# A change to a kernel

A Trainium2 kernel in raw Bass. Each change is traced through the code before it is run; then its result is given, and at the end why.

## The inputs

The reference program's inputs, by name, type and shape:

~~~text
x: float32 [32, 112, 512]
ctx_2048: float32 [32, 375, 512]
mask_Bx1xSxS2_ff0: float32 [32, 1, 112, 375]
L0_xattn_Wq: float32 [512, 512]
L0_xattn_bq: float32 [512]
L0_xattn_Wk: float32 [512, 128]
L0_xattn_bk: float32 [128]
L0_xattn_Wv: float32 [512, 128]
L0_xattn_bv: float32 [128]
L0_xattn_Wo: float32 [512, 512]
L0_xattn_bo: float32 [512]
L0_xattn_gamma: float32 [512]
L0_xattn_beta: float32 [512]
L1_xattn_Wq: float32 [512, 512]
L1_xattn_bq: float32 [512]
L1_xattn_Wk: float32 [512, 128]
L1_xattn_bk: float32 [128]
L1_xattn_Wv: float32 [512, 128]
L1_xattn_bv: float32 [128]
L1_xattn_Wo: float32 [512, 512]
L1_xattn_bo: float32 [512]
L1_xattn_gamma: float32 [512]
L1_xattn_beta: float32 [512]
~~~

## The kernel

This version passes the check below. Parts that the changes do not touch are left out, as marked.

~~~python
import concourse.bass as bass
from concourse import mybir
from contextlib import ExitStack
F32 = mybir.dt.float32
BF16 = mybir.dt.bfloat16
U32 = mybir.dt.uint32
I32 = mybir.dt.int32
ALU = mybir.AluOpType
ACT = mybir.ActivationFunctionType
AX_X = mybir.AxisListType.X
B, S, S2, D = 32, 112, 375, 512
NH, NKV, HD = 32, 8, 16
NG = NH // NKV
LAYERS = 2
PAR = 2
P = 128
DC = D // P
KC = 3
KCS = S2 // KC
GL = NG * S
SCALE = float(HD) ** -0.5
EPS = 1e-6
LOWEST = -3.0e38
UNITS = LAYERS * B // PAR
PER = B // PAR
TERMS = [(0, 0), (0, 1), (1, 0), (1, 1), (0, 2), (2, 0)]
NT = len(TERMS)
KT = NT * HD
PARTS = 3
KM = KT + PARTS
MLOADS = 4
MROW = B * S * S2 // (MLOADS * KCS)
BLOADS = 4
BROW = B * S * S2 // (BLOADS * P)
assert MROW * MLOADS * KCS == B * S * S2 == BROW * BLOADS * P
# ... lines 36 to 46 stand in the diff
    post = i - 1 + p
    proj = i + 1
    stored = i - 1
    return main, ahead, post, proj, stored
def exists(p, i):
    return tuple(0 <= n < UNITS for n in units(p, i))
def layers(p, i):
    return tuple(0 if n < PER else 1 for n in units(p, i))
def starts_layer(p, i):
    return isinstance(i, int) and (p, i) == (0, PER - 1)
def first_values(p, i):
    return isinstance(i, int) and (p, i) == (1, -1)
def first_outputs(p, i):
    return isinstance(i, int) and (p, i) == (1, 0)
def need(eng, sem, value):
    if isinstance(value, int) and value <= 0:
        return
    eng.wait_ge(sem, value)
# ... lines 65 to 67 left out
def cross_attention_two_layers(nc, xT_d, x_d, ctxT_d, mask_d, mflat_d, W, out):
    y_d = nc.dram_tensor("y_mid", (B, S, D), F32, kind="Internal").ap()
    yT_d = nc.dram_tensor("yT_mid", (B, P, DC * S), F32, kind="Internal").ap()
    mbits_d = mflat_d.rearrange("n p m -> (n p m)").rearrange("(n p m) -> n p m", n=BLOADS, p=P)
    with ExitStack() as ctx:
        def sb(name, shape, dt=F32):
            return ctx.enter_context(nc.sbuf_tensor(name, shape, dt))
        def ps(name, shape, dt=F32):
            return ctx.enter_context(nc.psum_tensor(name, shape, dt))
        def sem(name):
            return ctx.enter_context(nc.semaphore(name))
        def two(make, name, *a):
            return [make(f"{name}{n}", *a) for n in range(2)]
        wq = two(sb, "wq", [P, DC, NG, P])
        wk = two(sb, "wk", [P, DC, P])
        wv = two(sb, "wv", [P, DC, P])
        wo = two(sb, "wo", [P, NG, D])
        bq = two(sb, "bq", [P, NG])
        bqs = two(sb, "bqs", [P, NG])
        bk = two(sb, "bk", [P, 1])
        bv = two(sb, "bv", [KCS, P])
        bo = two(sb, "bo", [S, D])
        gamma = two(sb, "gamma", [S, D])
        beta = two(sb, "beta", [S, D])
        ident = sb("ident", [P, P])
        ident4 = sb("ident4", [S, NG, S])
        negident = sb("negident", [S, S], BF16)
        neghalf = sb("neghalf", [S, 1])
        zero = sb("zero", [S, 1])
        pause = sb("pause", [S, 1])
        warm = sb("warm", [1, 1])
        mcols = sb("mcols", [P, BLOADS])
        mcol = sb("mcol", [P, 1])
# ... lines 101 to 110 stand in the diff
        kr = sb("kr", [P, S2])
        kp = two(sb, "kp", [P, PARTS, S2], BF16)
        qs = two(sb, "qs", [P, NKV, GL], BF16)
        ks = two(sb, "ks", [P, NKV, S2], BF16)
        vs = two(sb, "vs", [KCS, KC, NKV, HD, 2])
        scratch = sb("scratch", [S, 2, S2])
# ... lines 117 to 121 left out
        probs = sb("probs", [P, PIECES, 2, GL])
        mbits = probs[:, :, :, :].rearrange("p a b c -> p (a b c)").bitcast(U32)
        oraw = [sb(f"oraw{h}", [P, GL]) for h in range(2)]
        oc = sb("oc", [P, GL])
        osum = sb("osum", [P, GL])
        orec = sb("orec", [P, GL])
        on = sb("on", [P, GL])
        res = sb("res", [S, D])
# ... lines 130 to 132 left out
        veps = sb("veps", [S, 1])
        rstd = sb("rstd", [S, 1])
        zg = sb("zg", [S, D])
        y = two(sb, "y", [S, D])
        yT = sb("yT", [P, DC, S])
        sc = [ps(f"sc{h}", [P, 512]) for h in range(2)]
        ms = [ps(f"ms{h}", [P, 2, 512]) for h in range(2)]
        pv = ps("pv", [P, 512])
        job = ps("job", [P, 512])
# ... lines 142 to 150 left out
        flag_col = sem("flag_col")
        flag_row = sem("flag_row")
        flag_ok = sem("flag_ok")
        ctx_in = two(sem, "ctx_in")
        mask_in = two(sem, "mask_in")
        xT_in = two(sem, "xT_in")
# ... lines 157 to 168 stand in the diff
        k_p3 = two(sem, "k_p3")
        q_p1 = two(sem, "q_p1")
        q_r = two(sem, "q_r")
        q_p2 = two(sem, "q_p2")
        q_p3 = two(sem, "q_p3")
        v_ready = two(sem, "v_ready")
        yT_ready = two(sem, "yT_ready")
        stack = [two(sem, f"stack{p}") for p in range(2)]
# ... lines 177 to 189 left out
        on_ready = two(sem, "on_ready")
        res_ready = two(sem, "res_ready")
        o_evac = two(sem, "o_evac")
        ln = two(sem, "ln")
        rs_ready = two(sem, "rs_ready")
# ... lines 195 to 197 left out
        yT_out = two(sem, "yT_out")
# ... lines 199 to 201 left out
        def _(sp):
            def count(value):
                return value if isinstance(value, int) else sp.snap(value)
            def batch(p, n, layer):
                return count(2 * n + p - B * layer)
            def load_ctx(p, n, layer):
                b, before = batch(p, n, layer), count(n)
                need(sp, v_ps[p], before)
                need(sp, k_ps[p], before)
                sp.dma_start(ctxT[p][:, :, :].rearrange("p a b -> p (a b)"), ctxT_d[b]).then_inc(ctx_in[p], 16)
            def load_mask(p, n, layer):
                b, before = batch(p, n, layer), count(2 * PIECES * n)
# ... lines 214 to 225 stand in the diff
                sp.wait_ge(sc_ps[p], half)
                need(sp, res_ready[p], before)
                need(sp, y_out[p], stored)
                src = x_d if layer == 0 else y_d
                sp.dma_start(xin[p][:, :], src[b]).then_inc(x_in[p], 16)
            def store_y(p, n, layer):
                b, made = batch(p, n, layer), count(n + 1)
                sp.wait_ge(y_ready[p], made)
                dst = y_d if layer == 0 else out
                sp.dma_start(dst[b], y[p][:, :]).then_inc(y_out[p], 16)
            def store_yT(p, n):
                b, made = batch(p, n, 0), count(n + 1)
                sp.wait_ge(yT_ready[p], made)
                sp.dma_start(yT_d[b], yT[:, :, :].rearrange("p a b -> p (a b)")).then_inc(yT_out[p], 16)
            def stack_terms(p, h, dst, src, which, of=range(PARTS)):
                for t, parts in enumerate(TERMS):
                    if parts[which] not in of:
                        continue
                    sp.dma_start(dst[HD * t:HD * t + HD, 4 * h:4 * h + 4, :].rearrange("d g n -> d (g n)"),
                                 src[64 * h:64 * h + 64, parts[which], :]).then_inc(stack[p][h], 16)
            def max_rows(p, h, value):
                sp.wait_ge(mt_evac[p], value)
                sp.dma_start(qs[p][KT:KM, 4 * h:4 * h + 4, :].rearrange("p g n -> p (g n)"), mT[:, :])\
                  .then_inc(m_rows[p][h], 16)
            def outputs(p, h, value):
                sp.wait_ge(pv_evac[p][h], value)
                sp.dma_start(osum[64 * h:64 * h + 64, :], oraw[h][1::2, :]).then_inc(sum_in[p], 16)
                sp.dma_start(oc[64 * h:64 * h + 64, :], oraw[h][0::2, :]).then_inc(o_in[p], 16)
            def slot(p, i, has, lay):
                main, ahead, post, proj, stored = units(p, i)
                m_ok, a_ok, p_ok, j_ok, s_ok = has
                o = 1 - p
                more = not isinstance(ahead, int) or 0 <= ahead + 1 < UNITS
                if j_ok:
                    keys, queries = count(proj + 1), count(2 * proj + 2)
                if m_ok:
                    outs = count(main + 1)
                    if p_ok:
                        weighted = count(2 * post + 2)
                if a_ok:
                    load_mask(o, ahead, lay[1])
                    stack_terms(o, 1, ks[o], kp[o], 1)
                if p_ok:
                    outputs(o, 1, count(post + 1))
                if a_ok:
# ... lines 271 to 302 stand in the diff
                    load_wk(1, w_in[1])
                    load_wq(1, w_in[1])
                    load_wv(1, w_in[1])
                    load_wo(1, w_in[1])
            def load_row(dst, L, key, landed):
                n = dst[L].shape[0]
                sp.dma_start(dst[L][:, :], W[L][key].to_broadcast([n, dst[L].shape[1]])).then_inc(landed, 16)
            def load_wk(L, landed):
                sp.dma_start(wk[L][:, :, :].rearrange("p a b -> p (a b)"), W[L]["Wk"]).then_inc(landed, 16)
                sp.dma_start(bk[L][:, :], W[L]["bk"]).then_inc(landed, 16)
            def load_wq(L, landed):
                sp.dma_start(wq[L][:, :, :, :].rearrange("p a b c -> p (a b c)"), W[L]["Wq"]).then_inc(landed, 16)
                sp.dma_start(bq[L][:, :], W[L]["bq"]).then_inc(landed, 16)
            def load_wv(L, landed):
                sp.dma_start(wv[L][:, :, :].rearrange("p a b -> p (a b)"), W[L]["Wv"]).then_inc(landed, 16)
                load_row(bv, L, "bv", landed)
            def load_wo(L, landed):
                sp.dma_start(wo[L][:, :, :].rearrange("p a b -> p (a b)"), W[L]["Wo"]).then_inc(landed, 16)
                load_row(bo, L, "bo", landed)
                load_row(gamma, L, "gamma", landed)
                load_row(beta, L, "beta", landed)
            load_wk(0, w_k)
# ... lines 325 to 335 stand in the diff
                sp.wait_ge(y_out[p], 16 * UNITS)
        @block.gpsimd
        def _(pool):
            nc.gpsimd.memset(ident[:, :], 0.0).then_inc(ids, 1)
            nc.gpsimd.memset(ident4[:, :, :], 0.0).then_inc(ids, 1)
            nc.gpsimd.memset(negident[:, :], 0.0).then_inc(ids, 1)
            nc.gpsimd.memset(zero[:, :], 0.0).then_inc(ids, 1)
            nc.gpsimd.memset(neghalf[:, :], -0.5).then_inc(ids, 1)
# ... lines 344 to 347 left out
            nc.gpsimd.affine_select(out=ident4[:, :, :], in_=ident4[:, :, :], compare_op=ALU.not_equal, fill=1.0,
                                    base=0, pattern=[[0, NG], [-1, S]], channel_multiplier=1).then_inc(idd, 1)
            nc.gpsimd.affine_select(out=negident[:, :], in_=negident[:, :], compare_op=ALU.not_equal, fill=-1.0,
                                    base=0, pattern=[[-1, S]], channel_multiplier=1).then_inc(idd, 1)
            def slot(p, i, has, lay):
                main, ahead, post, proj, stored = units(p, i)
                m_ok, a_ok, p_ok, j_ok, s_ok = has
# ... lines 355 to 359 left out
                def max_parts(u, h, n, before):
                    cols = mx[u][:, HH * h:HH * h + HH]
                    done = 4 * (2 * n + h)
                    pool.wait_ge(max_done[u], PAIRS * n + PAIRS // 2 * (h + 1))
                    if before is not None:
                        pool.wait_ge(mt_ps[before[0]], before[1])
                    nc.gpsimd.tensor_tensor(mp[:, 0, :], cols, zero[:, :].to_broadcast([S, HH]), ALU.add).then_inc(m_part[u], 1)
                    pool.wait_ge(m_part[u], done + 1)
                    nc.gpsimd.tensor_tensor(mr[:, :], cols, mp[:, 0, :], ALU.subtract).then_inc(m_part[u], 1)
                    pool.wait_ge(m_part[u], done + 2)
                    nc.gpsimd.tensor_tensor(mp[:, 1, :], mr[:, :], zero[:, :].to_broadcast([S, HH]), ALU.add).then_inc(m_part[u], 1)
                    pool.wait_ge(m_part[u], done + 3)
                    nc.gpsimd.tensor_tensor(mp[:, 2, :], mr[:, :], mp[:, 1, :], ALU.subtract)\
                      .then_inc(m_part[u], 1)
                def weighted(h):
                    cols = slice(GL // 2 * h, GL // 2 * (h + 1))
                    if h == 0:
# ... lines 377 to 415 stand in the diff
            def slot(p, i, has, lay):
                main, ahead, post, proj, stored = units(p, i)
                m_ok, a_ok, p_ok, j_ok, s_ok = has
                o = 1 - p
                if starts_layer(p, i):
                    act.wait_ge(w_in[1], 16 * NW[1])
                    act.wait_ge(consts, 3)
                def exp(k):
                    if not m_ok:
                        return
                    if k == 0 and p_ok:
                        act.wait_ge(pv_ps[o], 2 * post + 1)
                    if k == HALF and p_ok:
                        act.wait_ge(pv_ps[o], 2 * post + 2)
                    for j in range(2):
                        act.wait_ge(sc_ps[p], 2 * (PIECES * main + k) + j + 1)
                        nc.scalar.activation(probs[0:KCS, k, j, :], sc[j][0:KCS, 0:GL], ACT.Exp)\
                          .then_inc(exp_done[p], 1)
                def pv_out(u, h, n, before):
                    act.wait_ge(pv_ps[u], 2 * n + h + 1)
                    if before is not None:
                        need(act, sum_in[1 - u], 32 * before)
                        need(act, o_in[1 - u], 32 * before)
                    nc.scalar.copy(oraw[h][:, :], pv[:, 0:GL]).then_inc(pv_evac[u][h], 1)
                def m_out(u, h, n, before):
                    act.wait_ge(mt_ps[u], 2 * n + h + 1)
# ... lines 442 to 491 stand in the diff
                            nc.scalar.copy(qp[:, 1, cols], qr[:, cols]).then_inc(q_p2[p], 1)
            act.wait_ge(warm_set, 1)
            nc.scalar.activation(warm[:, :], warm[:, :], ACT.Exp)
            act.wait_ge(w_k, 16 * NK)
            act.wait_ge(consts, 2)
            run(act, slot)
        @block.vector
        def _(dve):
            nc.vector.memset(warm[:, :], 0.0).then_inc(warm_set, 1)
            for p in range(PAR):
                nc.vector.memset(qs[p][:, :, :].bitcast(U32), 0)
                nc.vector.memset(ks[p][:, :, :], 1.0)
                last = nc.vector.memset(vs[p][:, :, :, :, 1], 1.0)
            last.then_inc(consts, 1)
            dve.wait_ge(w_q, 16 * NQ)
            nc.vector.tensor_scalar(bqs[0][:, :], bq[0][:, :], SCALE, None, ALU.mult).then_inc(consts, 1)
# ... lines 508 to 516 left out
            def slots(masked):
                def slot(p, i, has, lay):
                    main, ahead, post, proj, stored = units(p, i)
                    m_ok, a_ok, p_ok, j_ok, s_ok = has
# ... lines 521 to 528 left out
                    def maximum(j):
                        dve.wait_ge(ms_ps[o], PAIRS * ahead + j + 1)
                        if masked:
                            nc.vector.tensor_tensor(scratch[:, :, :], ms[j % 2][0:S, :, 0:S2],
                                                    mask[o][:, :].unsqueeze(1).to_broadcast([S, 2, S2]), ALU.add)\
                              .then_inc(m_masked[o], 1)
                            dve.wait_ge(m_masked[o], PAIRS * ahead + j + 1)
                            nc.vector.tensor_reduce(mx[o][:, 2 * j:2 * j + 2], scratch[:, :, :], AX_X, ALU.max)\
                              .then_inc(max_done[o], 1)
                            dve.wait_ge(max_done[o], PAIRS * ahead + j + 1)
                        else:
                            nc.vector.tensor_reduce(mx[o][:, 2 * j:2 * j + 2], ms[j % 2][0:S, :, 0:S2], AX_X, ALU.max)\
                              .then_inc(max_done[o], 1)
# ... lines 542 to 549 left out
                    def reciprocal(n):
                        if n == 0:
                            dve.wait_ge(sum_in[o], 32 * (post + 1))
                        nc.vector.reciprocal(orec[:, S * n:S * n + S], osum[:, S * n:S * n + S])\
                          .then_inc(o_rec[o], 1)
                    def residual():
                        dve.wait_ge(o_ps[p], stored + 1)
                        dve.wait_ge(res_ready[p], stored + 1)
                        nc.vector.tensor_tensor(tsum[:, :], job[0:S, 0:D], res[:, :], ALU.add)\
                          .then_inc(o_evac[p], 1)
                    def statistics():
                        dve.wait_ge(o_evac[p], stored + 1)
                        nc.vector.bn_stats(stats[:, :], tsum[:, :]).then_inc(ln[p], 1)
                    def deviation():
                        dve.wait_ge(ln[p], 3 * stored + 1)
                        nc.vector.memset(pause[:, :], 0.0)
                        nc.vector.bn_aggr(mv[:, :], stats[:, :]).then_inc(ln[p], 1)
                        dve.wait_ge(ln[p], 3 * stored + 2)
                        nc.vector.tensor_scalar(veps[:, :], mv[:, 1:2], EPS, None, ALU.add).then_inc(ln[p], 1)
                    def centred():
                        nc.vector.scalar_tensor_tensor(out=zg[:, :], in0=tsum[:, :], scalar=mv[:, 0:1], in1=gamma[lay[4]][:, :],
                                                       op0=ALU.subtract, op1=ALU.mult).then_inc(zg_ready[p], 1)
                    def result_rows():
                        dve.wait_ge(rs_ready[p], stored + 1)
                        dve.wait_ge(zg_ready[p], stored + 1)
                        need(dve, y_out[p], 16 * stored)
                        if not isinstance(stored, int) or 0 < stored <= PER:
                            need(dve, t_ps[p], stored if lay[4] == 0 else PER)
                        nc.vector.scalar_tensor_tensor(out=y[p][:, :], in0=zg[:, :], scalar=rstd[:, 0:1], in1=beta[lay[4]][:, :],
                                                       op0=ALU.mult, op1=ALU.add).then_inc(y_ready[p], 1)
                    for k in range(PIECES):
                        if k == 0 and a_ok and masked:
# ... lines 582 to 607 stand in the diff
            with dve.If(any_mask == 0):
                run(dve, slots(False))
            with dve.Else():
                run(dve, slots(True))
        @block.tensor
        def _(pe):
            def slots(masked):
                def slot(p, i, has, lay):
                    main, ahead, post, proj, stored = units(p, i)
                    m_ok, a_ok, p_ok, j_ok, s_ok = has
# ... lines 618 to 624 left out
                    job_free = [(o_evac[p], stored + 1) if s_ok else (mt_evac[p], 2 * main + 1) if m_ok else None]
                    def take_job_bank():
                        if job_free[0] is not None:
                            pe.wait_ge(*job_free[0])
                    def scores(k):
                        chunk, groups = piece(k)
                        if k == 0 or k == HALF:
                            pe.wait_ge(m_rows[p][k // HALF], 16 * (main + 1))
                        rows = slice(KCS * chunk, KCS * chunk + KCS)
                        for j, g in enumerate(groups):
# ... lines 635 to 638 left out
                            last = nc.tensor.matmul(sc[j][0:KCS, 0:GL], ks[p][0:KM, g, rows], qs[p][0:KM, g, :],
                                                    start=True, stop=not masked)
                            if masked:
                                last = nc.tensor.matmul(sc[j][0:KCS, 0:GL], mask[p][:, rows],
# ... lines 643 to 645 left out
                    def maximum(j):
                        if j % (PAIRS // 2) == 0:
                            pe.wait_ge(stack[o][2 * j // PAIRS], 16 * NSTACK * (ahead + 1))
                        if j >= 2:
                            pe.wait_ge(max_done[o], PAIRS * ahead + j - 1)
                        elif m_ok:
                            pe.wait_ge(max_done[p], PAIRS * main + PAIRS - 1 + j)
                        for n in range(2):
                            g, c = (2 * j + n) // NG, (2 * j + n) % NG
                            last = nc.tensor.matmul(ms[j % 2][0:S, n, 0:S2], qs[o][0:KT, g, S * c:S * c + S], ks[o][0:KT, g, :],
                                                    start=True, stop=True)
                        last.then_inc(ms_ps[o], 1)
                    def values(u, h, n):
# ... lines 659 to 668 left out
                        for chunk in range(KC):
                            pe.wait_ge(exp_done[u], 2 * (PIECES * n + HALF * h + 2 * chunk + 2))
                            for j in range(4):
                                last = nc.tensor.matmul(pv[32 * j:32 * j + 32, 0:GL],
# ... lines 673 to 675 left out
                        last.then_inc(pv_ps[u], 1)
# ... lines 677 to 682 left out
                    def project_values(chunks):
                        if 0 in chunks:
                            take_job_bank()
                        for c in chunks:
                            for t in range(DC):
                                last = nc.tensor.matmul(job[0:KCS, P * c:P * c + P], ctxT[o][:, t, KCS * c:KCS * c + KCS],
                                                        wv[lay[1]][:, t, :], start=(t == 0), stop=(t == DC - 1))
                        if KC - 1 in chunks:
                            last.then_inc(v_ps[o], 1)
                            job_free[0] = (v_ready[o], ahead + 1)
                    def project_keys(chunks):
                        if 0 in chunks:
                            if p_ok:
                                pe.wait_ge(pv_evac[o][1], post + 1)
                            pe.wait_ge(ctx_in[p], 16 * (proj + 1))
                        for t in chunks:
                            last = nc.tensor.matmul(pv[:, 0:S2], wk[lay[3]][:, t, :], ctxT[p][:, t, :],
# ... lines 700 to 717 stand in the diff
                        elif p_ok:
                            pe.wait_ge(pv_evac[o][1], post + 1)
                        pe.wait_ge(y_ready[p], stored + 1)
                        for t in range(DC):
# ... lines 722 to 769 stand in the diff
            pe.wait_ge(w_k, 16 * NK)
            pe.wait_ge(w_q, 16 * NQ)
            slots(False)(*FIRST, exists(*FIRST), layers(*FIRST))
            pe.wait_ge(idd, 3)
            pe.wait_ge(flag_col, BLOADS + 1)
# ... lines 775 to 777 left out
            with pe.If(any_mask == 0):
                run(pe, slots(False), after=FIRST)
            with pe.Else():
                run(pe, slots(True), after=FIRST)
FIRST = (0, -1)
def run(eng, slot, after=None):
    def at(i):
# ... lines 785 to 837 left out
~~~

## The check

Each version is built for the chip and then run in the instruction-level simulator with its race detector on. The run must end, and the outputs must be finite and agree with the reference within bounds. A version can fail by a data race, a semaphore race, a deadlock, NaN or inf, wrong values, a read of memory that it has not written, or a refusal by the build. The simulator fills memory that was never written with NaN and refuses most reads of bytes that still belong to an earlier tile. The race detector takes semaphore waits and drains, with what follows from them, as order. Queue order serves between TensorE's matmuls and transposes, except in the row-tile case below; on another engine it does not order a compute instruction's write after an earlier compute instruction's read, whatever the distance. It also counts as data races, when nothing orders them, two engines on one PSUM bank and 32-partition quadrant, reads included; two matmuls from different row tiles of one tiling mode into one bank and quadrant; and two Pool instructions in which different Q7 cores both read or both write the same 16 partitions, the cores being counted from each operand's start partition. A wait on an engine's compute instruction covers its earlier compute instructions. Most reads of SBUF or PSUM bytes last written under another tensor's name are refused, padding included.

## Change 1, to the kernel above

~~~diff
--- before.py
+++ after.py
@@ -36,11 +36,25 @@
 PIECES = 12
 HALF = PIECES // 2
 PAIRS = NH // 2
-PAIRS_AT = [2, 2, 1, 2, 0, 1, 1, 1, 2, 2, 1, 1]
-PAIR0 = [sum(PAIRS_AT[:k]) for k in range(PIECES + 1)]
+PAIRS_AT = [[1, 1, 1, 1, 1, 1, 1, 2, 1, 2, 2, 2], [1, 1, 1, 1, 2, 1, 1, 1, 2, 2, 2, 1]]
+PAIR0 = [[sum(at[:k]) for k in range(PIECES + 1)] for at in PAIRS_AT]
 HH = NH // 2
 NSTACK = 2 * NT
-assert KCS * KC == S2 and PAIR0[-1] == PAIRS and KM <= P and PAIR0[7] >= PAIRS // 2
+LATE_HEADS_AT = [{}, {0: (2,), 1: (3,)}]
+HEADS_AT = [{10: (0,), 11: (1,)}, {8: (0,), 9: (1,), 10: (2,), 11: (3,)}]
+KEYS_AT = [{2: (0,), 3: (1, 2), 4: (3,)}, {2: (0, 1), 3: (2, 3)}]
+VALUES_AT = [{1: (0, 1), 2: (2,)}, {4: (0, 1), 5: (2,)}]
+QUERIES_AT = [{4: (0,), 5: (1,), 6: (2,), 7: (3,)}, {}]
+COLUMNS_AT = [(9, 3), (7, 2)]
+TURNED_AT = [6, 6]
+FIRST_HALF_AT = [8, 7]
+QUERY_PARTS_AT = [7, 4]
+RESIDUAL_AT = [0, 1]
+ROWS_AT = [4, 3]
+RECIPROCALS_AT = [4, 4]
+KEYS_END = [max(at) for at in KEYS_AT]
+VALUES_END = [max(at) for at in VALUES_AT]
+assert KCS * KC == S2 and KM <= P and all(at[-1] == PAIRS and at[n[0]] >= PAIRS // 2 for at, n in zip(PAIR0, COLUMNS_AT))
 def units(p, i):
     main = i
     ahead = i + p
@@ -101,10 +115,10 @@
         mrow = sb("mrow", [1, 2])
         mflag = sb("mflag", [1, 1], I32)
         ctxT = two(sb, "ctxT", [P, DC, S2])
-        xT = two(sb, "xT", [P, DC, S])
+        xT = sb("xT", [P, DC, PAR, S])
         xin = two(sb, "xin", [S, D])
         mask = two(sb, "mask", [S, S2])
-        qf = sb("qf", [P, GL])
+        qf = sb("qf", [P, PAR, GL])
         qr = sb("qr", [P, GL])
         qp = sb("qp", [P, PARTS, GL], BF16)
         kf = sb("kf", [P, S2])
@@ -157,12 +171,12 @@
         x_in = two(sem, "x_in")
         k_ps = two(sem, "k_ps")
         v_ps = two(sem, "v_ps")
-        q_ps = two(sem, "q_ps")
+        q_ps = sem("q_ps")
         o_ps = two(sem, "o_ps")
         t_ps = two(sem, "t_ps")
         mt_ps = two(sem, "mt_ps")
         k_evac = two(sem, "k_evac")
-        q_evac = two(sem, "q_evac")
+        q_evac = sem("q_evac")
         k_p1 = two(sem, "k_p1")
         k_r = two(sem, "k_r")
         k_p2 = two(sem, "k_p2")
@@ -214,12 +228,12 @@
                 need(sp, sc_ps[p], before)
                 sp.dma_start(mask[p][:, :], mask_d[b]).then_inc(mask_in[p], 16)
             def load_xT(p, n, layer):
-                b, before = batch(p, n, layer), count(n)
+                b, before = batch(p, n, layer), count(2 * n)
                 turned = count(16 * (n - PER) + 16) if layer == 1 else 0
-                need(sp, q_ps[p], before)
+                need(sp, q_ps, before)
                 need(sp, yT_out[p], turned)
                 src = xT_d if layer == 0 else yT_d
-                sp.dma_start(xT[p][:, :, :].rearrange("p a b -> p (a b)"), src[b]).then_inc(xT_in[p], 16)
+                sp.dma_start(xT[:, :, p, :], src[b].rearrange("p (a b) -> p a b", a=DC)).then_inc(xT_in[p], 16)
             def load_x(p, n, layer):
                 b, before, half = batch(p, n, layer), count(n), count(2 * (PIECES * n + HALF))
                 stored = count(16 * (n - PER) + 16) if layer == 1 else 0
@@ -271,32 +285,44 @@
                     stack_terms(o, 1, qs[o], qp, 0)
                 if m_ok:
                     max_rows(p, 1, count(2 * main + 2))
+                turned = stored if p == 1 else stored - 1
+                if not isinstance(turned, int) and lay[4] == 0 or isinstance(turned, int) and 0 <= turned < PER:
+                    store_yT(o, turned)
                 if s_ok:
                     store_y(p, stored, lay[4])
-                if more and not (isinstance(ahead, int) and ahead + 1 == 0):
-                    after = lay[3] if not isinstance(ahead, int) else 0 if ahead + 1 < PER else 1
-                    load_ctx(o, ahead + 1, after)
-                    load_xT(o, ahead + 1, after)
+                if p == 1 and (not isinstance(proj, int) or 0 < proj + 1 < UNITS):
+                    after = lay[3] if not isinstance(proj, int) else 0 if proj + 1 < PER else 1
+                    for u in range(PAR):
+                        load_xT(u, proj + 1, after)
+                if more and p == 0 and not (isinstance(ahead, int) and ahead + 1 == 0):
+                    load_ctx(o, ahead + 1, lay[3] if not isinstance(ahead, int) else 0 if ahead + 1 < PER else 1)
                 if m_ok:
                     load_x(p, main, lay[0])
                 if j_ok:
                     sp.wait_ge(k_p3[p], keys)
                     stack_terms(p, 0, ks[p], kp[p], 1)
+                if more and p == 1 and not (isinstance(ahead, int) and ahead + 1 == 0):
+                    load_ctx(o, ahead + 1, lay[3] if not isinstance(ahead, int) else 0 if ahead + 1 < PER else 1)
+                if j_ok:
                     sp.wait_ge(q_p1[p], queries)
                     stack_terms(p, 0, qs[p], qp, 0, of=(0,))
+                    if p == 1:
+                        sp.wait_ge(q_p2[p], queries)
+                        stack_terms(p, 0, qs[p], qp, 0, of=(1,))
+                if a_ok and p == 1:
+                    max_rows(o, 0, count(2 * ahead + 1))
                 if m_ok:
                     if p_ok:
                         sp.wait_ge(on_ready[o], weighted)
                     outputs(p, 0, outs)
-                if a_ok:
+                if a_ok and p == 0:
                     max_rows(o, 0, count(2 * ahead + 1))
                 if j_ok:
-                    sp.wait_ge(q_p2[p], queries)
-                    stack_terms(p, 0, qs[p], qp, 0, of=(1,))
+                    if p == 0:
+                        sp.wait_ge(q_p2[p], queries)
+                        stack_terms(p, 0, qs[p], qp, 0, of=(1,))
                     sp.wait_ge(q_p3[p], queries)
                     stack_terms(p, 0, qs[p], qp, 0, of=(2,))
-                if s_ok and lay[4] == 0:
-                    store_yT(p, stored)
                 if isinstance(i, int) and (p, i) == FIRST:
                     load_wo(0, w_in[0])
                 if isinstance(i, int) and (p, i) == (1, 1):
@@ -325,11 +351,11 @@
             load_ctx(0, 0, 0)
             load_wq(0, w_q)
             load_xT(0, 0, 0)
+            load_xT(1, 0, 0)
             for n in range(BLOADS):
                 sp.dma_start(mbits[:, BROW * n:BROW * (n + 1)], mbits_d[n]).then_inc(mf_in[n], 16)
             load_wv(0, w_v)
             load_ctx(1, 0, 0)
-            load_xT(1, 0, 0)
             sp.wait_ge(consts, 1)
             run(sp, slot)
             for p in range(PAR):
@@ -377,39 +403,67 @@
                         pool.wait_ge(o_in[o], 32 * (post + 1))
                     pool.wait_ge(o_rec[o], 4 * post + 2 * h + 2)
                     nc.gpsimd.tensor_tensor(on[:, cols], oc[:, cols], orec[:, cols], ALU.mult).then_inc(on_ready[o], 1)
-                if m_ok:
-                    max_parts(p, 1, main, (p, 2 * main + 1))
-                if s_ok:
-                    pool.wait_ge(ln[p], 3 * (stored + 1))
-                    nc.gpsimd.tensor_tensor(rstd[:, :], veps[:, :], neghalf[:, :], ALU.pow).then_inc(rs_ready[p], 1)
-                if p_ok:
-                    pool.wait_ge(x_in[o], 16 * (post + 1))
-                    if s_ok:
-                        pool.wait_ge(o_evac[p], stored + 1)
-                    nc.gpsimd.tensor_tensor(res[:, :], xin[o][:, :], bo[lay[2]][:, :], ALU.add).then_inc(res_ready[o], 1)
-                if j_ok:
+                def key_parts():
                     pool.wait_ge(k_p1[p], proj + 1)
                     nc.gpsimd.tensor_tensor(kr[:, :], kf[:, :], kp[p][:, 0, :], ALU.subtract).then_inc(k_r[p], 1)
                     pool.wait_ge(k_p2[p], proj + 1)
                     nc.gpsimd.tensor_tensor(kp[p][:, 2, :], kr[:, :], kp[p][:, 1, :], ALU.subtract).then_inc(k_p3[p], 1)
-                if p_ok:
-                    weighted(0)
-                if a_ok:
-                    max_parts(o, 0, ahead, (p, 2 * main + 2) if m_ok else None)
-                if j_ok:
+                def query_rests():
                     for h in range(2):
                         cols = slice(GL // 2 * h, GL // 2 * (h + 1))
                         pool.wait_ge(q_p1[p], 2 * proj + h + 1)
-                        nc.gpsimd.tensor_tensor(qr[:, cols], qf[:, cols], qp[:, 0, cols], ALU.subtract)\
+                        nc.gpsimd.tensor_tensor(qr[:, cols], qf[:, p, cols], qp[:, 0, cols], ALU.subtract)\
                           .then_inc(q_r[p], 1)
-                if p_ok:
-                    weighted(1)
-                if j_ok:
+                def query_parts():
                     for h in range(2):
                         cols = slice(GL // 2 * h, GL // 2 * (h + 1))
                         pool.wait_ge(q_p2[p], 2 * proj + h + 1)
                         nc.gpsimd.tensor_tensor(qp[:, 2, cols], qr[:, cols], qp[:, 1, cols], ALU.subtract)\
                           .then_inc(q_p3[p], 1)
+                def deviations():
+                    pool.wait_ge(ln[p], 3 * (stored + 1))
+                    nc.gpsimd.tensor_tensor(rstd[:, :], veps[:, :], neghalf[:, :], ALU.pow).then_inc(rs_ready[p], 1)
+                def residual_rows():
+                    pool.wait_ge(x_in[o], 16 * (post + 1))
+                    if s_ok:
+                        pool.wait_ge(o_evac[p], stored + 1)
+                    nc.gpsimd.tensor_tensor(res[:, :], xin[o][:, :], bo[lay[2]][:, :], ALU.add).then_inc(res_ready[o], 1)
+                if m_ok:
+                    max_parts(p, 1, main, (p, 2 * main + 1))
+                if p == 0:
+                    if s_ok:
+                        deviations()
+                    if p_ok:
+                        residual_rows()
+                    if j_ok:
+                        key_parts()
+                    if p_ok:
+                        weighted(0)
+                    if a_ok:
+                        max_parts(o, 0, ahead, (p, 2 * main + 2) if m_ok else None)
+                    if j_ok:
+                        query_rests()
+                    if p_ok:
+                        weighted(1)
+                    if j_ok:
+                        query_parts()
+                else:
+                    if s_ok:
+                        deviations()
+                    if j_ok:
+                        key_parts()
+                    if p_ok:
+                        residual_rows()
+                    if j_ok:
+                        query_rests()
+                    if p_ok:
+                        weighted(0)
+                    if a_ok:
+                        max_parts(o, 0, ahead, (p, 2 * main + 2) if m_ok else None)
+                    if j_ok:
+                        query_parts()
+                    if p_ok:
+                        weighted(1)
             run(pool, slot)
         @block.scalar
         def _(act):
@@ -442,50 +496,61 @@
                     if before is not None:
                         need(act, m_rows[before[0]][1 - h], 16 * before[1])
                     nc.scalar.copy(mT[:, :], job[0:PARTS * HH, 0:S]).then_inc(mt_evac[u], 1)
+                def k_out():
+                    act.wait_ge(k_ps[p], proj + 1)
+                    if a_ok:
+                        act.wait_ge(k_r[o], ahead + 1)
+                    if m_ok:
+                        act.wait_ge(stack[p][0], 16 * NSTACK * (main + 1))
+                        act.wait_ge(stack[p][1], 16 * NSTACK * (main + 1))
+                    nc.scalar.activation(kf[:, :], pv[:, 0:S2], ACT.Identity, bias=bk[lay[3]][:, 0:1])\
+                      .then_inc(k_evac[p], 1)
+                    act.wait_ge(k_evac[p], proj + 1)
+                    nc.scalar.copy(kp[p][:, 0, :], kf[:, :]).then_inc(k_p1[p], 1)
+                def q_out(heads):
+                    act.wait_ge(q_ps, 2 * proj + heads[-1] // 2 + 1)
+                    if heads[0] == 0:
+                        for u in range(PAR):
+                            need(act, q_r[u], 2 * proj)
+                    for c in heads:
+                        nc.scalar.activation(qf[:, :, S * c:S * c + S],
+                                             job[:, PAR * S * (c % 2):PAR * S * (c % 2 + 1)].rearrange("p (u l) -> p u l", u=PAR),
+                                             ACT.Identity, bias=bqs[lay[3]][:, c:c + 1], scale=SCALE).then_inc(q_evac, 1)
+                def rows_out():
+                    act.wait_ge(t_ps[p], stored + 1)
+                    if not isinstance(stored, int) or 2 * stored + p > 0:
+                        need(act, yT_out[o], 16 * (stored + p))
+                    nc.scalar.copy(yT[:, :, :].rearrange("p a b -> p (a b)"), pv[:, 0:GL])\
+                      .then_inc(yT_ready[p], 1)
                 for k in range(PIECES):
                     exp(k)
                     if k == 0 and p_ok:
                         pv_out(o, 1, post, post + o)
-                    if k == 4 and j_ok:
-                        act.wait_ge(k_ps[p], proj + 1)
-                        if a_ok:
-                            act.wait_ge(k_r[o], ahead + 1)
-                        if m_ok:
-                            act.wait_ge(stack[p][0], 16 * NSTACK * (main + 1))
-                            act.wait_ge(stack[p][1], 16 * NSTACK * (main + 1))
-                        nc.scalar.activation(kf[:, :], pv[:, 0:S2], ACT.Identity, bias=bk[lay[3]][:, 0:1])\
-                          .then_inc(k_evac[p], 1)
-                        act.wait_ge(k_evac[p], proj + 1)
-                        nc.scalar.copy(kp[p][:, 0, :], kf[:, :]).then_inc(k_p1[p], 1)
-                    if k == 3 and m_ok:
-                        m_out(p, 1, main, (p, main + 1))
-                    if k == 5 and j_ok:
+                    if k == KEYS_END[p] + 1 and j_ok:
                         act.wait_ge(k_r[p], proj + 1)
                         nc.scalar.copy(kp[p][:, 1, :], kr[:, :]).then_inc(k_p2[p], 1)
-                    if k == 6 and s_ok and lay[4] == 0:
-                        act.wait_ge(t_ps[p], stored + 1)
-                        if not isinstance(stored, int) or 2 * stored + p > 0:
-                            need(act, yT_out[o], 16 * (stored + p))
-                        nc.scalar.copy(yT[:, :, :].rearrange("p a b -> p (a b)"), pv[:, 0:GL])\
-                          .then_inc(yT_ready[p], 1)
-                    if k == 6 and j_ok:
-                        act.wait_ge(q_ps[p], proj + 1)
+                    if k == COLUMNS_AT[p][1] and m_ok:
+                        m_out(p, 1, main, (p, main + 1))
+                    if k == KEYS_END[p] and j_ok:
+                        k_out()
+                    if k == TURNED_AT[p] and s_ok and lay[4] == 0:
+                        rows_out()
+                    if k in QUERIES_AT[p] and QUERIES_AT[p][k][-1] % 2 == 1 and j_ok:
+                        q_out((QUERIES_AT[p][k][-1] - 1, QUERIES_AT[p][k][-1]))
+                    if k == QUERY_PARTS_AT[p] and j_ok:
                         if a_ok:
                             act.wait_ge(q_r[o], 2 * (ahead + 1))
                             act.wait_ge(stack[o][0], 16 * NSTACK * (ahead + 1))
                             act.wait_ge(stack[o][1], 16 * NSTACK * (ahead + 1))
-                        for c in range(NG):
-                            nc.scalar.activation(qf[:, S * c:S * c + S], job[:, S * c:S * c + S], ACT.Identity,
-                                                 bias=bqs[lay[3]][:, c:c + 1], scale=SCALE).then_inc(q_evac[p], 1)
                         for h in range(2):
                             cols = slice(GL // 2 * h, GL // 2 * (h + 1))
-                            act.wait_ge(q_evac[p], NG * proj + 2 * h + 2)
-                            nc.scalar.copy(qp[:, 0, cols], qf[:, cols]).then_inc(q_p1[p], 1)
-                    if k == 7 and m_ok:
+                            act.wait_ge(q_evac, NG * proj + 2 * h + 2)
+                            nc.scalar.copy(qp[:, 0, cols], qf[:, p, cols]).then_inc(q_p1[p], 1)
+                    if k == FIRST_HALF_AT[p] and m_ok:
                         pv_out(p, 0, main, main + p if p_ok else None)
-                    if k == 7 and a_ok:
+                    if k == COLUMNS_AT[p][0] and a_ok:
                         m_out(o, 0, ahead, (p, main + 1) if m_ok else None)
-                    if k == 8 and j_ok:
+                    if k == QUERY_PARTS_AT[p] + 2 and j_ok:
                         for h in range(2):
                             cols = slice(GL // 2 * h, GL // 2 * (h + 1))
                             act.wait_ge(q_r[p], 2 * proj + h + 1)
@@ -582,26 +647,20 @@
                             dve.wait_ge(mask_in[o], 16 * (ahead + 1))
                         if k == 7 and a_ok and not masked:
                             dve.wait_ge(mask_in[o], 16 * (ahead + 1))
-                        for step in range(max(PAIRS_AT[k], 1)):
-                            if a_ok and step < PAIRS_AT[k]:
-                                maximum(PAIR0[k] + step)
-                            if k == 0 and step == 0 and s_ok:
+                        for step in range(max(PAIRS_AT[p][k], 1)):
+                            if a_ok and step < PAIRS_AT[p][k]:
+                                maximum(PAIR0[p][k] + step)
+                            if k == RESIDUAL_AT[p] and step == 0 and s_ok:
                                 residual()
                                 statistics()
                                 deviation()
-                            if k == 2 and step == 0 and a_ok:
+                            if k == VALUES_END[p] and step == 0 and a_ok:
                                 values()
-                            if k == 4 and s_ok:
+                            if k == ROWS_AT[p] and step == 0 and s_ok:
                                 centred()
                                 result_rows()
-                            if k == 4 and p_ok:
-                                reciprocal(0)
-                            if k == 5 and p_ok:
-                                reciprocal(1)
-                            if k == 6 and p_ok:
-                                reciprocal(2)
-                            if k == 7 and p_ok:
-                                reciprocal(3)
+                            if step == 0 and 0 <= k - RECIPROCALS_AT[p] < NG and p_ok:
+                                reciprocal(k - RECIPROCALS_AT[p])
                 return slot
             dve.wait_ge(flag_ok, 2)
             any_mask = dve.value_load(mflag[0:1, 0:1], min_val=0, max_val=1)
@@ -700,18 +759,18 @@
                                                     start=(t == 0), stop=(t == DC - 1))
                         if DC - 1 in chunks:
                             last.then_inc(k_ps[p], 1)
-                    def project_outputs(heads):
+                    def project_outputs(u, n, layer, heads):
                         if 0 in heads:
                             take_job_bank()
-                            pe.wait_ge(on_ready[o], 2 * post + 1)
+                            pe.wait_ge(on_ready[u], 2 * n + 1)
                         if 2 in heads:
-                            pe.wait_ge(on_ready[o], 2 * post + 2)
+                            pe.wait_ge(on_ready[u], 2 * n + 2)
                         for c in heads:
-                            last = nc.tensor.matmul(job[0:S, 0:D], on[:, S * c:S * c + S], wo[lay[2]][:, c, :],
+                            last = nc.tensor.matmul(job[0:S, 0:D], on[:, S * c:S * c + S], wo[layer][:, c, :],
                                                     start=(c == 0), stop=(c == NG - 1))
                         if NG - 1 in heads:
-                            last.then_inc(o_ps[o], 1)
-                            job_free[0] = (o_evac[o], post + 1)
+                            last.then_inc(o_ps[u], 1)
+                            job_free[0] = (o_evac[u], n + 1)
                     def transpose_rows():
                         if j_ok:
                             pe.wait_ge(k_evac[p], proj + 1)
@@ -722,48 +781,48 @@
                             last = nc.tensor.transpose(pv[:, S * t:S * t + S], y[p][:, P * t:P * t + P], ident[0:S, 0:S])
                         last.then_inc(t_ps[p], 1)
                     def project_queries(heads):
+                        if heads[0] % 2 == 0:
+                            take_job_bank()
                         if 0 in heads:
-                            take_job_bank()
-                            pe.wait_ge(xT_in[p], 16 * (proj + 1))
+                            for u in range(PAR):
+                                pe.wait_ge(xT_in[u], 16 * (proj + 1))
                         for c in heads:
                             for t in range(DC):
-                                last = nc.tensor.matmul(job[:, S * c:S * c + S], wq[lay[3]][:, t, c, :], xT[p][:, t, :],
+                                last = nc.tensor.matmul(job[:, PAR * S * (c % 2):PAR * S * (c % 2 + 1)], wq[lay[3]][:, t, c, :],
+                                                        xT[:, t, :, :].rearrange("p u l -> p (u l)"),
                                                         start=(t == 0), stop=(t == DC - 1))
-                        if NG - 1 in heads:
-                            last.then_inc(q_ps[p], 1)
-                            job_free[0] = (q_evac[p], NG * (proj + 1))
+                        if heads[-1] % 2 == 1:
+                            last.then_inc(q_ps, 1)
+                            job_free[0] = (q_evac, NG * proj + heads[-1] + 1)
                     for k in range(PIECES):
-                        pairs = iter(range(PAIR0[k], PAIR0[k + 1]) if a_ok else ())
+                        pairs = iter(range(PAIR0[p][k], PAIR0[p][k + 1]) if a_ok else ())
                         def next_maximum():
                             for j in [j for _, j in zip(range(1), pairs)]:
                                 maximum(j)
                         if m_ok:
                             scores(k)
-                        next_maximum()
+                        if k > 0 or p == 0:
+                            next_maximum()
+                        if k in LATE_HEADS_AT[p] and s_ok:
+                            project_outputs(p, stored, lay[4], LATE_HEADS_AT[p][k])
                         if k == 0 and p_ok:
                             values(o, 1, post)
-                        if k == 1 and a_ok:
-                            project_values((0, 1))
-                        if k == 2 and a_ok:
-                            project_values((2,))
-                        if k == 3 and j_ok:
-                            project_keys((0,))
-                        if k == 3 and m_ok:
+                        if k in KEYS_AT[p] and j_ok:
+                            project_keys(KEYS_AT[p][k])
+                        if k == COLUMNS_AT[p][1] and m_ok:
                             max_columns(p, 1, main)
-                        if k == 4 and j_ok:
-                            project_keys((1, 2, 3))
-                        if k == 5 and j_ok:
-                            project_queries((0, 1))
-                        if k == 6 and s_ok and lay[4] == 0:
+                        if k in VALUES_AT[p] and a_ok:
+                            project_values(VALUES_AT[p][k])
+                        if k == TURNED_AT[p] and s_ok and lay[4] == 0:
                             transpose_rows()
-                        if k == 6 and j_ok:
-                            project_queries((2, 3))
-                        if k == 7 and m_ok:
+                        if k in QUERIES_AT[p] and j_ok:
+                            project_queries(QUERIES_AT[p][k])
+                        if k == FIRST_HALF_AT[p] and m_ok:
                             values(p, 0, main)
-                        if k == 7 and a_ok:
+                        if k == COLUMNS_AT[p][0] and a_ok:
                             max_columns(o, 0, ahead)
-                        if k >= 8 and p_ok:
-                            project_outputs((k - 8,))
+                        if k in HEADS_AT[p] and p_ok:
+                            project_outputs(o, post, lay[2], HEADS_AT[p][k])
                         next_maximum()
                 return slot
             pe.wait_ge(idd, 3)
~~~

### Trace

1. The hunks in order.
 - Constants: per-parity schedule tables.
 - `xT`, `qf`: one tile each with a PAR axis. `q_ps`, `q_evac`: single semaphores.
 - SP: `load_xT` is strided; `store_yT`, `load_ctx` and the stacks move.
 - Pool: the blocks become functions, with another order for p = 1.
 - ACT: `k_out`, `q_out`, `rows_out` follow tables; `qf` takes both parities from `job`.
 - DVE: residual, values, rows and reciprocals follow tables.
 - PE: queries for both parities run in slot p=0; output heads 2 and 3 of parity 1 run in the next slot.

2. Tables. `PAIRS_AT[0]` is seven ones, then 2,1,2,2,2: sum 16. `PAIRS_AT[1]` has prefix 1,2,3,4,6,7,8,9,11,13,15,16. The assertion needs 8 by COLUMNS_AT: PAIR0[0][9] = 10, PAIR0[1][7] = 8. Both hold.

3. Query counts. `q_ps` rises where `heads[-1] % 2 == 1`, so at c=1 and c=3: two per proj. ACT waits `2 * proj + heads[-1] // 2 + 1`, which is 1 then 2 for proj 0, and 61, 62 for proj 30. `q_evac` gains one per c. PE takes the bank again for c=2 after `NG * proj + 2`. Columns are 0:224 and 224:448 of a 512-column bank. The `start` of c=1 clears bits for the whole bank, but c=0's group has ended; the Trainium skill's PSUM page says bits are cleared, not data. This closes.

4. Are `qf` and `xT` overwritten too early? `q_out` waits `q_r[u]` at 2*proj for both u; parity 1's rests of proj−1 are made in the preceding slot (1, i−1). Those rests followed `q_p1`, so ACT's own reads are covered too. `load_xT(u, proj+1)` in slot (1,i) waits `q_ps` ≥ 2(i+2), reached by slot (0,i). For unit 0 both loads precede the slots. At n=16 the wait is `yT_out[u]` ≥ 16, long met. The strided destination keeps partitions in dim 0, with disjoint bytes for u=0 and 1.

5. Shared `qp` and `qr` in slot 1. ACT at k=4 waits `q_r[0]` and both `stack[0]` counts for unit i+1. The last stack term followed `q_p3`, so Pool's read of `qr` is over before `q_p1[1]` lets Pool write it. SP issues the half-1 stacks of unit (0,i+1) at the start of slot (1,i). No cycle.

6. `job` handover. Slot (0,i) puts heads 0 and 1 of (1,i−1) there at k=10 and 11; slot (1,i) runs heads 2 and 3 at k=0 and 1 as `(p, stored)`, the same unit. Nothing else takes `job` between. The next taker is `max_columns` at k=2 with `job_free = (o_evac[1], stored+1)`; its inner lines are left out. DVE's residual at k=1 waits `o_ps[1]`, raised by head 3 at k=1. In slot (1,−1) `job_free` is None: is `job` free at k=4? `maximum(0)` at k=0 already waited for all 12 terms of `stack[0][0]`, which follow ACT's last `q_evac`. This closes.

7. `on` has one buffer and late readers. `weighted(0)` in slot (1,i) comes after `residual_rows`, which waits `o_evac[1]` ≥ stored+1; that DVE add waited `o_ps[1]`, so heads 2 and 3 have read. In slot 0 the same wait on `o_evac[0]` precedes `weighted`. `res` is held by that wait too.

8. `pv`. Slot 0: values at k=0, keys at 2 to 4, transposes at 6, values at 8. Keys wait `pv_evac[o][1]`; transposes wait `k_evac`. Slot 1 uses 0, 2–3, 6, 7. The opening waits of `values` are left out; the order of users is kept.

9. SP order in slot 1: `max_rows(p,1)` needs ACT k=2; `store_yT(0,i−1)` is ready from slot 0; `store_y` needs DVE k=3; `load_x` needs scores through k=5; `k_p3` needs k=4; `load_ctx(0,i+2)` needs `v_ps[0]` = i+2, from project_values at k=4 and 5. Next come q_p1 (k=4), q_p2 (k=6), `max_rows(o,0)` (ACT k=7), then `outputs` on `on_ready`. Does anything before k=6 need a later SP item? Scores at k=6 need `m_rows[1][1]`, already issued before `store_y`. Pool's `query_rests` needs q_p1 and `x_in[0]` from slot 0. No cycle. Slot 0's `outputs` needs `weighted(1)`, after `query_rests` (ACT k=7) and `max_parts` (eight pairs, DVE k=7). That is met without `max_rows(o,0)`.

10. ks stacks against scores: `load_x` waits for the first six pieces before the half-0 stacks; `load_mask` waits for all 12 before half 1. Their order stays.

11. `yT` is one tile. `rows_out` in slot 1 waits `yT_out[0]` ≥ 16(stored+1), from the store early in the same slot; slot 0 waits `yT_out[1]` ≥ 16·stored, the store of turned = i−2, placed before `store_y`. Is every unit stored at the layer edge? Turned 15 of parity 1 falls in slot (0,17), where lay[4] is already 1, so only the integer branch stores it. The loop bounds in `run` are left out. `0 < stored <= PER` in `result_rows` treats stored = 16 as an integer case, and `(1, 1)` is an integer slot, so dynamic slots start at 2 or later and turned ≥ 0 there. The printed lines show no missed store.

12. DVE's own reuse. `zg`, `tsum` and `mv` are rewritten only after `statistics` waited `o_evac`, which covers earlier DVE instructions. Each reciprocal runs once, at step 0. `kr`: Pool's next write follows `k_p1`, and the PE keys behind it followed a `stack` wait that needed `k_p3`.

13. Space: `qf` grows by 1792 bytes per partition and `xT` is unchanged; the total cannot be formed. Operands: the ACT read of `job` as [P,2,112] and the write of `qf[:, :, S*c:S*c+S]` match in shape, and Pool touches SBUF only.

14. The riskiest new accesses are the split output projection, closed by `job_free` on `o_evac[1]` and the `o_evac` wait before `weighted`, and the late `yT` store at the layer edge, which rests on unseen loop bounds. No printed line leads to a fault; the forecast is a pass.

Verdict before the run: it passes the check (chance of passing: 79 in 100).

### Result

The version passed the check. It also gave the right result on a Trainium2 chip.

## Why change 1 passed

A near version failed with a data race:

~~~text
PsumBankConflict: PSUM bank conflict (core 0): Activation READ(job) and the earlier PE WRITE(job) both use PSUM bank 7, partitions 0-31, and nothing orders them: the earlier instruction is PE instruction #12 and engine Activation is only synchronized with PE instructions through #8.
Prior Instruction I-8088 :  PE Matmult out=[dt.float32@job_set+224:[[512, 128], [1, 224]]] in=[dt.float32@xT_set+672:[[896, 128], [1, 224]], dt.float32@wq0_set+1664:[[2048, 128], [1, 128]]] start_tensor_calc=False stop_tensor_calc=True tile_size=(128, 128) tile_position=(0, 0)  update:S[q_ps]++1
[cut]
~~~

From that version to this one:

~~~diff
--- before.py
+++ after.py
@@ -37,5 +37,5 @@
 HALF = PIECES // 2
 PAIRS = NH // 2
-PAIRS_AT = [[1, 1, 1, 1, 1, 1, 1, 2, 1, 2, 2, 2],[1, 1, 1, 1, 2, 1, 1, 1, 2, 2, 2, 1]]
+PAIRS_AT = [[1, 1, 1, 1, 1, 1, 1, 2, 1, 2, 2, 2], [1, 1, 1, 1, 2, 1, 1, 1, 2, 2, 2, 1]]
 PAIR0 = [[sum(at[:k]) for k in range(PIECES + 1)] for at in PAIRS_AT]
 HH = NH // 2
@@ -229,5 +229,5 @@
                 sp.dma_start(mask[p][:, :], mask_d[b]).then_inc(mask_in[p], 16)
             def load_xT(p, n, layer):
-                b, before = batch(p, n, layer), count(NG * n)
+                b, before = batch(p, n, layer), count(2 * n)
                 turned = count(16 * (n - PER) + 16) if layer == 1 else 0
                 need(sp, q_ps, before)
@@ -509,5 +509,5 @@
                     nc.scalar.copy(kp[p][:, 0, :], kf[:, :]).then_inc(k_p1[p], 1)
                 def q_out(heads):
-                    act.wait_ge(q_ps, NG * proj + heads[-1] + 1)
+                    act.wait_ge(q_ps, 2 * proj + heads[-1] // 2 + 1)
                     if heads[0] == 0:
                         for u in range(PAR):
@@ -536,6 +536,6 @@
                     if k == TURNED_AT[p] and s_ok and lay[4] == 0:
                         rows_out()
-                    if k in QUERIES_AT[p] and j_ok:
-                        q_out(QUERIES_AT[p][k])
+                    if k in QUERIES_AT[p] and QUERIES_AT[p][k][-1] % 2 == 1 and j_ok:
+                        q_out((QUERIES_AT[p][k][-1] - 1, QUERIES_AT[p][k][-1]))
                     if k == QUERY_PARTS_AT[p] and j_ok:
                         if a_ok:
@@ -792,6 +792,7 @@
                                                         xT[:, t, :, :].rearrange("p u l -> p (u l)"),
                                                         start=(t == 0), stop=(t == DC - 1))
-                        last.then_inc(q_ps, len(heads))
-                        job_free[0] = (q_evac, NG * proj + heads[-1] + 1)
+                        if heads[-1] % 2 == 1:
+                            last.then_inc(q_ps, 1)
+                            job_free[0] = (q_evac, NG * proj + heads[-1] + 1)
                     for k in range(PIECES):
                         pairs = iter(range(PAIR0[p][k], PAIR0[p][k + 1]) if a_ok else ())
~~~

The easiest place to break is `job`. Two query heads share its one bank, at columns 0:224 and 224:448, while the Scalar engine evacuates it. The line that keeps it right is `if heads[-1] % 2 == 1:` before `last.then_inc(q_ps, 1)`, paired with `act.wait_ge(q_ps, 2 * proj + heads[-1] // 2 + 1)`. ACT reads only after both heads are written. PE then starts c=2 only after `take_job_bank()` on `q_evac` at `NG * proj + 2`.

The near version raised `q_ps` by `len(heads)` after each head, and `q_out` ran for one head. Head 1 skips `take_job_bank()`, because `heads[0] % 2` is 1, so nothing held its matmuls back from ACT's read of head 0.

The message names the write: `job_set+224`, with `wq0_set+1664` = 3·512 + 128, so t=3 of c=1. ACT is ordered only through #8, likely head 0's last matmul, and #9 to #12 are head 1's four. The read is likely head 0's `activation`.

The rule is in the message and in the Trainium skill's PSUM page: two engines on one bank and 32-partition quadrant conflict even at disjoint columns. The near version's behaviour on a chip was not run.

The trace in hindsight. The forecast was right. Step 3 decided it: its counts 1, 2 and 61, 62 and the wait at `NG * proj + 2` recount correctly. It did not say that one signal per pair also keeps ACT's read off PE's write to the same bank, and step 14 ranked other accesses as riskier.

Step 12 is false in "`tsum` and `mv` are rewritten only after `statistics` waited `o_evac`" as to `tsum`: `residual()` writes it before that wait. The earlier `dve.wait_ge(zg_ready[p], stored+1)` in `result_rows` covers `centred`'s read.

Steps 6, 8 and 11 rested partly on left-out lines; step 11's "dynamic slots start at 2 or later" was inferred. The passing run settles these for the paths that it executed.

To carry over. When a projection is split into groups sharing one PSUM bank and 32-partition quadrant, check that the evacuating engine waits for the last group written before the next bank handover, since disjoint columns do not separate two engines.
